# A change to a kernel

A Trainium2 kernel in raw Bass. Each change is traced through the code before it is run; then its result is given, and at the end why.

## The inputs

From the reference program:

~~~python
kernel_name = 'mk_sandwich_d1_jaxref_r8_cf1b76'
~~~

The reference program's inputs, by name, type and shape:

~~~text
L0_attn_x: float32 [16, 256, 256]
L0_attn_W_Q: float32 [16, 256, 128]
L0_attn_W_K: float32 [16, 256, 128]
L0_attn_W_V: float32 [16, 256, 128]
L0_attn_W_O: float32 [16, 128, 256]
L0_attn_b_Q: float32 [16, 128]
L0_attn_b_K: float32 [16, 128]
L0_attn_b_V: float32 [16, 128]
L0_attn_b_O: float32 [256]
L0_ffn_gate_W_packed: int32 [2048, 128]
L0_ffn_gate_scales: float32 [2048, 8]
L0_ffn_up_W_packed: int32 [2048, 128]
L0_ffn_up_scales: float32 [2048, 8]
L0_ffn_down_W_packed: int32 [256, 1024]
L0_ffn_down_scales: float32 [256, 64]
~~~

## The kernel

This version passes the check below. Parts that the changes do not touch are left out, as marked.

~~~python
import concourse.bass as bass
from concourse import mybir
from contextlib import ExitStack
F32 = mybir.dt.float32
F32R = mybir.dt.float32r
I32 = mybir.dt.int32
F16 = mybir.dt.float16
ALU = mybir.AluOpType
ACT = mybir.ActivationFunctionType
P = 128
D = 256
KT = D // P
HEADS = 16
E = 128
SEQ = 256
CHUNK = 512
TT = CHUNK // P
TOKENS = 16 * SEQ
NCH = TOKENS // CHUNK
HG = 4
EPS = 1e-5
MASKED = -100000.0 * float(E) ** 0.5
SCALE = float(E) ** -0.5
MLP = 2048
NT = MLP // P
BLK = 32
PIECES = 3 * NT
GELU_C = 0.7978845608028654
GELU_A = 0.044715
def both(a, b, h):
    return (a, h), (b, h if a == "q" else h + 1)
PAIRS = [both("q", "k", 0), both("q", "k", 1), both("v", "v", 0), both("v", "v", 2),
# ... lines 33 to 38 left out
FIRST_PAIRS = 6
def piece_of_step(n):
    c, j = n // HEADS, n % HEADS
    if c and j in W4_SLOTS:
        piece = (c - 1) * len(W4_SLOTS) + W4_SLOTS.index(j)
        return piece if piece < PIECES else None
    return None
def w4_place(unit):
    q, r = unit // 3, unit % 3
    return 4 * q + 2 * r if r < 2 else 2 * NT + 2 * q
def pairs_of_step(n):
    first = FIRST_PAIRS + 2 * n
    return range(first, min(first + 2, len(PAIRS)))
RAW = 2
FB, UB = 3, 3
W4_SLOTS = [1, 3, 5, 7, 9, 11, 13, 15]
X1_ROOTS, NEXT_ROOTS = 9, 13
class Tally:
    def __init__(self, sem, value=0):
        self.sem, self.value = sem, value
    def add(self, ins, by=1):
        ins.then_inc(self.sem, by)
        self.value += by
        return self.value
def split_count(kind, h):
    return 1 + [(kind, h) in pair for pair in PAIRS].index(True)
STEPS_ALL = NCH * HEADS
def step_plan(n):
    last = STEPS_ALL - 1
# ... lines 68 to 78 left out
    if n % HEADS == HEADS - 2:
        plan += [("xT", 0)]
    if n > 2:
        plan += [("out", n - 3)]
    if n % HEADS == HEADS - 2:
        plan += [("xT", 1)]
    if n > 1:
        plan += [("z", n - 2)]
    plan += [("pT", n - 1), ("scores", n + 1)]
    return plan + values if n % HG == 1 else plan
STEPS = [(n, kind, m) for n in range(STEPS_ALL + 1) for kind, m in step_plan(n)]
def vector_steps():
    for n in range(STEPS_ALL + 1):
        plan = step_plan(n)
        if n > 1 and ("scores", n + 1) in plan:
            plan.remove(("z", n - 2))
            plan.insert(plan.index(("scores", n + 1)) + 1, ("z", n - 2))
        yield from ((n, kind, m) for kind, m in plan)
FULLS = ("q", "k", "v", "z", "xT")
LAST_Z = ("z", STEPS_ALL - 1)
def whole(kind, m):
    return kind == "v" and m % 2 == 1
def full_key(n, kind, m):
    if kind == "xT":
        return (kind, n // HEADS + 1, m)
    if kind == "v":
        return (kind, n // HG, m)
    return (kind, m)
def full_places():
    place = {("xT", 0, 0): 0, ("xT", 0, 1): 1, ("q", 0): 2, ("k", 0): 3}
    gates, late, at = {}, [], len(place)
    for n, kind, m in STEPS:
        if kind == "gu" and m < 2:
            gates[m] = at
            at += 1
        elif kind in FULLS:
            key = full_key(n, kind, m)
            if kind == "z" and n == STEPS_ALL:
                at = place["z", m - 1] + FB
            if whole(kind, m):
                late.append(at)
            place[key] = at
            at += 1
    return place, gates, late
PLACE, GATES, LATE = full_places()
ORDER = {place: i for i, place in enumerate(sorted(PLACE.values()))}
SPLITS = {place: i for i, place in enumerate(sorted(set(PLACE.values()) - set(LATE)))}
COPIES = {place: i for i, place in enumerate(LATE)}
def bank_of(key):
    return PLACE[key] % FB
def nth(key):
    return ORDER[PLACE[key]] + 1
def split(key):
    return SPLITS[PLACE[key]] + 1
def copied(key):
    return COPIES[PLACE[key]] + 1
class Memory:
    def __init__(self, nc, ctx):
        def sb(name, shape, dt=F32):
            return ctx.enter_context(nc.sbuf_tensor(name, shape, dt))
        self.ident = sb("ident", [P, P])
        self.power = sb("power", [P, TT])
        self.stream = sb("stream", [P, TT, D])
# ... lines 142 to 148 left out
        self.x_in = sb("x_in", [P, TT, D])
# ... lines 150 to 183 left out
        self.first_raw = [self.raw[:, 0], self.raw[:, 1],
                          *(self.x_res[:, 2 * i:2 * i + 2, :] for i in range(2)),
                          *(p[:].rearrange("p a u b j -> p (a u b j)")[:, 0:2 * D].rearrange(
                              "p (a d) -> p a d", a=2) for p in self.back)]
        self.given = self.stream[:].rearrange("p (h a) d -> p h (a d)", h=2)
        places = [raw, backs[:].rearrange("p n a u b j -> p (n a u b j)")[:, 0:TT * D]]
        self.given_turned = [v.rearrange("p (a t h j) -> p a t h j", t=TT, h=2, j=BLK)
                             for v in places]
        def bank(name, shape):
            return ctx.enter_context(nc.psum_tensor(name, shape, F32))
# ... lines 194 to 199 left out
    def w4_at(self, part, piece):
        if piece < 2 * HEADS:
            return self.wqk_p[part][:].rearrange("p h m k e -> p (h m) k e")[:, piece:]
        return self.wv_p[part][:, piece - 2 * HEADS:]
    def raw_of(self, n):
        return self.first_raw[n] if n < FIRST_PAIRS else self.raw[:, n % RAW]
    def parts_of(self, pair):
        (kind, h), _ = pair
        if kind == "q":
            return [p[:, h].rearrange("p m k e -> p m (k e)") for p in self.wqk_p]
        if kind == "v":
            return [p[:, h:h + 2].rearrange("p h k e -> p h (k e)") for p in self.wv_p]
        return [p[:, h:h + 2] for p in self.wo_p]
class Signals:
    def __init__(self, nc, ctx):
        def sem(name):
            return ctx.enter_context(nc.semaphore(name))
# ... lines 217 to 224 left out
        self.w4 = sem("w4_dequantised")
        self.w4_hi = sem("w4_hi")
        self.w4_lo = sem("w4_lo")
        self.w4_stored = sem("w4_stored")
        self.w4_all = [sem(f"w4_loaded{q}") for q in range(NT // 2)]
        self.first_x = [sem(f"first_x_loaded{t}") for t in range(TT)]
        self.first_xn = sem("first_xn_ready")
        self.first_xT = sem("first_half_xT_ready")
        self.first_hi = sem("first_half_xT_hi")
        self.x = sem("x_loaded")
        self.xres = sem("x_res_loaded")
        self.res_used = sem("residual_added")
        self.stored = sem("x1_stored")
        self.given = sem("given_turned")
        self.given_sent = sem("turned_given_stored")
        self.given_back = sem("turned_given_back")
        self.var = sem("variance_ready")
        self.rstd = sem("rstd_ready")
        self.xn = sem("xn_ready")
        self.full = sem("full_ready")
        self.hi = sem("full_hi")
        self.lo = sem("full_lo")
        self.late = sem("v_late_copied")
        self.scores = sem("scores_ready")
        self.masked = sem("masked_ready")
# ... lines 250 to 260 left out
        self.pool = sem("pool_chain")
        self.xT = sem("x1nT_ready")
        self.xT_hi = sem("x1nT_hi")
        self.xT_lo = sem("x1nT_lo")
# ... lines 265 to 268 left out
        self.tanh = sem("tanh_ready")
        self.inter = sem("inter_ready")
        self.iT_hi = sem("inter_hi")
        self.iT_lo = sem("inter_lo")
        self.down = sem("down_ready")
        self.down_used = sem("down_evacuated")
        self.last_down = sem("last_down_ready")
        self.last_y = sem("last_y_ready")
        self.y = sem("y_ready")
        self.yres = sem("y_res_loaded")
        self.y_stored = sem("y_stored")
def x1_norm(c):
    return 2 * c + 2
def next_norm(c):
    return 2 * c + 3
def y_norm(c):
    return 2 * NCH + 2 * c + (2 if c < NCH else 1)
def y_next_norm(c):
    return 2 * NCH + 2 * c + 3
def mlp_plan(c, j):
    ahead = [("gu", j + 2)] if c < NCH - 1 or j + 2 < NT else []
    if c == 0 and j < 3:
        ahead = [("gu", 4)] if j == 0 else []
    if c == NCH - 1 and j >= NT - 4:
        ahead = [("gu", NT - 2), ("gu", NT - 1)] if j == NT - 4 else []
    if j == NT - 3:
        return ahead + ([("xT", 0)] if c < NCH - 1 else []) + [("down", j)]
    if j == NT - 2:
        return [("down", j)] + ahead
    return ahead + [("down", j)]
MLP_STEPS = [(c, j, kind, m) for c in range(NCH) for j in range(NT) for kind, m in mlp_plan(c, j)]
def slot(n):
    c, m = n // NT, n % NT
    if c == 0 and m < 4:
        return m % 2
    if c == 0:
        return (m - 2) % 3 if m < NT - 2 else m - NT + 3
    if n == NCH * NT - 1:
        return 0
    return 1 if m == NT - 1 else m % 3
def before_in_slot(n):
    return next((i for i in range(n - 1, -1, -1) if slot(i) == slot(n)), None)
def load_program(sp, mem, s, x_v, w_pairs, biases, words_v, scales_v, w4_v, x1_v, turned_v, given_v, out_v):
    half = TT // 2
    def chunk(view, c):
        return view[:, c * TT:(c + 1) * TT, :]
    def part_of(view, c, i):
        return view[:, c * TT + i * half:c * TT + (i + 1) * half, :]
    def load_w4(unit):
        q, r = unit // 3, unit % 3
        if r < 2:
            sp.wait_ge(s.full, nth(("k", (NCH - 1) * HEADS + 2 * q + r)))
        else:
            sp.wait_ge(s.full, nth(("v", (NCH - 1) * (HEADS // HG) + (2 * q + 1) // HG, TT - 1)))
        sp.wait_ge(s.w4_stored, 32 * PIECES)
        at = w4_place(unit)
        for part in range(2):
            sp.dma_start(mem.w4_at(part, at)[:, 0:2].bitcast(F32),
                         w4_v[part][:, 2 * unit:2 * unit + 2]).then_inc(s.w4_all[q], 16)
    def load_pair(n):
        if n < FIRST_PAIRS:
            sp.dma_start(mem.raw_of(n), w_pairs[n]).then_inc(s.first_w[n], 16)
        else:
            sp.wait_ge(s.w_split, n - RAW + 1 if n >= FIRST_PAIRS + RAW else RAW)
            sp.dma_start(mem.raw_of(n), w_pairs[n]).then_inc(s.w[n % RAW], 16)
    def next_x(c, i):
        if c:
            sp.wait_ge(s.xn, c)
        else:
            sp.wait_ge(s.first_xn, TT)
        if c == NCH - 1:
            sp.wait_ge(s.stored, 32 * (NCH - 2))
        src = part_of(x_v, c + 1, i) if c < NCH - 1 else part_of(x1_v, 0, i)
        sp.dma_start(mem.x_in[:, i * half:(i + 1) * half], src).then_inc(s.x, 16)
    def store_x1(c, i):
        sp.wait_ge(s.res_used, (c - 1) * 2 + i + 1)
        sp.dma_start(part_of(x1_v, c - 1, i),
                     mem.stream[:, i * half:(i + 1) * half]).then_inc(s.stored, 16)
    def load_res(c, i):
        if c:
            sp.wait_ge(s.res_used, c * 2)
        sp.dma_start(mem.x_res[:, i * half:(i + 1) * half], part_of(x_v, c, i)).then_inc(s.xres, 16)
    def w4_load(n):
        if n:
            sp.wait_ge(s.w4, n)
        sp.dma_start(mem.words[:], words_v[:, n * P:(n + 1) * P]).then_inc(s.words, 16)
        sp.dma_start(mem.scale[:], scales_v[:, n * P:(n + 1) * P].unsqueeze(1).broadcast_to(
            [P // 16, 16, P])).then_inc(s.words, 16)
    def w4_store(n):
        sp.wait_ge(s.w4_lo, n + 1)
        for part, src in enumerate((mem.w4_hi[:].bitcast(F32), mem.w4[:])):
            sp.dma_start(w4_v[part][:, n:n + 1], src.unsqueeze(1)).then_inc(s.w4_stored, 16)
    def send(n):
        i = n % 2
        sp.wait_ge(s.turned, 2 * n + 2)
        if n >= 2:
            sp.wait_ge(s.back, 64 * (n - 1))
        sp.dma_start(turned_v[i].rearrange("a i k c -> (a i) k c"),
                     mem.turned[:].rearrange("p k u b j -> p k (u b j)")).then_inc(s.sent, 16)
    def fetch(n):
        i = n % 2
        if n >= 2:
            sp.wait_ge(s.full, nth(("z", n - 2)))
        sp.wait_ge(s.sent, 16 * (n + 1))
        for k in range(4):
            sp.dma_start(mem.back[i][32 * k:32 * k + 32].rearrange("p a u b j -> p a (u b j)"),
                         turned_v[i][:, :, k].rearrange("a i c -> i a c")).then_inc(s.back, 16)
    def turn_given(n):
        view = mem.given_turned[0 if n < NCH - 1 else 1]
        sp.wait_ge(s.given, 2 * n + 2)
        if n:
            sp.wait_ge(s.given_back, 64 * n)
        sp.dma_start(given_v.rearrange("k i a c -> (k i) a c"),
                     view.rearrange("p a t h j -> p a (t h j)")).then_inc(s.given_sent, 16)
        sp.wait_ge(s.given_sent, 16 * (n + 1))
        for a in range(4):
            sp.dma_start(view[32 * a:32 * a + 32].rearrange("p k t h j -> p k (t h j)"),
                         given_v[:, :, a].rearrange("k i c -> i k c")).then_inc(s.given_back, 16)
    for t in range(TT):
        sp.dma_start(mem.x_in[:, t:t + 1], x_v[:, t:t + 1, :]).then_inc(s.first_x[t], 16)
    for n in range(FIRST_PAIRS):
        load_pair(n)
        if n == 1:
            bq, bk, bv, bo = biases
            for dst, src in ((mem.bias_q, bq), (mem.bias_k, bk), (mem.bias_v, bv)):
                sp.dma_start(dst[:], src[:, :]).then_inc(s.bias, 16)
            for i in range(2):
                sp.dma_start(mem.bias_o[:, i:i + 1], bo[i * P:(i + 1) * P].unsqueeze(1)).then_inc(s.bias, 16)
    for n in pairs_of_step(0):
        load_pair(n)
    for n in range(STEPS_ALL):
        c, j = n // HEADS, n % HEADS
        send(n)
        for pair in pairs_of_step(n + 1):
            load_pair(pair)
        fetch(n)
        if c and j == 5:
            turn_given(c - 1)
        if n == HEADS - 1:
            w4_load(0)
        done = piece_of_step(n - 1) if n else None
        if done is not None:
            w4_store(done)
            if done + 1 < PIECES:
                w4_load(done + 1)
        if j in (3, 5):
            next_x(c, (j - 3) // 2)
        elif c and j in (11, 13):
            store_x1(c, (j - 11) // 2)
        elif j == 15:
            load_res(c, 0)
            if c == NCH - 1:
                load_res(c, 1)
        elif c and j == 1:
            load_res(c - 1, 1)
        if c == NCH - 1 and j % HG == 1:
            for unit in (j // 2, j // 2 + 1):
                load_w4(unit)
    for unit in range(HEADS // 2, HEADS - 2):
        load_w4(unit)
    def finish_y(c):
        sp.wait_ge(s.y, c + 1)
        dst = chunk(out_v, c - 1) if c else chunk(x1_v, NCH - 1)
        sp.dma_start(dst, mem.stream[:]).then_inc(s.y_stored, 16)
        sp.dma_start(mem.x_res[:], chunk(x1_v, c)).then_inc(s.yres, 16)
    sp.wait_ge(s.stored, 32 * (NCH - 1))
    for c in range(NCH):
        if c == NCH - 2:
            sp.wait_ge(s.y_stored, 16)
        if c < NCH - 1:
            if c:
                sp.wait_ge(s.xT, c * KT)
            else:
                sp.wait_ge(s.xn, NCH)
            sp.dma_start(mem.x_in[:], chunk(x1_v, c + 1)).then_inc(s.x, 16)
        if c == 0:
            for unit in range(HEADS - 2, PIECES // 2):
                load_w4(unit)
        if c == NCH - 1:
            sp.wait_ge(s.y_stored, 16)
        turn_given(NCH - 1 + c)
        finish_y(c)
    for i in range(2):
        sp.wait_ge(s.last_y, i + 1)
        sp.dma_start(part_of(out_v, NCH - 1, i),
                     mem.stream[:, i * half:(i + 1) * half]).then_inc(s.y_stored, 16)
    sp.wait_ge(s.y_stored, 16 * NCH + 32)
def scalar_program(act, mem, s):
    def full(n, dst, bank, bias=None):
        act.wait_ge(s.full, n)
        if bias is None:
            return act.activation(dst, bank, ACT.Copy)
        return act.activation(dst, bank, ACT.Identity, bias=bias)
    def queries(n, i, bank, bias):
        by_half = bank.rearrange("p (b r e) -> p b r e", r=2, e=P)
        full(n, mem.qT[i][0][:], by_half[:, :, 1, :], bias)
        act.activation(mem.q_early[i][:], by_half[:, :, 0, :], ACT.Identity,
                       bias=bias).then_inc(s.hi, 1)
    def keys(n, i, bank, bias):
        by_half = bank.rearrange("p (b r e) -> p b r e", r=2, e=P)
        full(n, mem.kT[i][0][:], bank, bias)
        act.activation(mem.k_early[i][:], by_half[:, :, 0, :], ACT.Identity,
                       bias=bias).then_inc(s.hi, 1)
    def exps(u, i, b):
        act.wait_ge(s.masked, u + 1)
        pr, nmax, sums = mem.probs[b], mem.nmax[i][b], mem.sums[i][:, 2 * b:2 * b + 2]
        act.activation(pr[:, 0:P], pr[:, 0:P], ACT.Exp, bias=nmax[:, 0:1],
                       scale=-1.0, accum_out=sums[:, 0:1])
        act.activation(pr[:, P:384], pr[:, P:384], ACT.Exp, bias=nmax[:, 1:2],
                       scale=-1.0, accum_out=sums[:, 1:2]).then_inc(s.exp, 1)
    def w4_hi(n):
        act.wait_ge(s.w4, n + 1)
        if n:
            act.wait_ge(s.w4_stored, n * 32)
        act.activation(mem.w4_hi[:], mem.w4[:], ACT.Copy).then_inc(s.w4_hi, 1)
    def square(n, j):
        act.wait_ge(s.gate, n + 1)
        act.activation(mem.th[j % 2], mem.gbank[slot(n)][:], ACT.Square).then_inc(s.sq, 1)
    def tanh(n, j):
        act.wait_ge(s.arg, n + 1)
        act.activation(mem.th[j % 2], mem.th[j % 2], ACT.Tanh,
                       scale=GELU_C * GELU_A).then_inc(s.tanh, 1)
    def inter_hi(n, j):
        act.wait_ge(s.inter, n + 1)
        act.activation(mem.iT[j % 4][0], mem.act_v[j % 2], ACT.Copy).then_inc(s.iT_hi, 1)
    def weights_hi(n):
        if n < FIRST_PAIRS:
            act.wait_ge(s.first_w[n], 16)
        else:
            act.wait_ge(s.w[n % RAW], 16 * ((n - FIRST_PAIRS) // RAW + 1))
        act.activation(mem.parts_of(PAIRS[n])[0], mem.raw_of(n), ACT.Copy).then_inc(s.w_hi, 1)
    weights_hi(0)
    act.wait_ge(s.first_xT, 1)
    for kt in range(KT):
        act.activation(mem.xnT[0][:, kt, 0:SEQ], mem.ubank[kt][:, 0:SEQ],
                       ACT.Copy).then_inc(s.first_hi, 1)
    weights_hi(1)
    for kt in range(KT):
        key = ("xT", 0, kt)
        full(nth(key), mem.xnT[0][:, kt, SEQ:], mem.fbank[bank_of(key)][:, 0:SEQ]).then_inc(s.hi, 1)
    for n in range(2, FIRST_PAIRS):
        weights_hi(n)
    act.wait_ge(s.bias, 80)
    queries(nth(("q", 0)), 0, mem.fbank[bank_of(("q", 0))][:], mem.bias_q[:, 0:1])
    keys(nth(("k", 0)), 0, mem.fbank[bank_of(("k", 0))][:], mem.bias_k[:, 0:1])
    for n, kind, m in STEPS:
        c, j, h = n // HEADS, n % HEADS, m % HEADS
        if kind in FULLS:
            key = full_key(n, kind, m)
            count, bank = nth(key), mem.fbank[bank_of(key)][:]
            if kind == "q":
                queries(count, h % 2, bank, mem.bias_q[:, h:h + 1])
# ... lines 521 to 527 left out
            elif whole(kind, m):
                full(count, mem.v_late[:, m // 2, :], bank).then_inc(s.late, 1)
            elif kind == "v":
                full(count, mem.v[0][:, m // 2, :], bank).then_inc(s.hi, 1)
            elif kind == "z":
                full(count, mem.zT[0][:], bank, mem.bias_v[:, h:h + 1]).then_inc(s.hi, 1)
            else:
                full(count, mem.xnT[0][:, m, :], bank).then_inc(s.hi, 1)
        elif kind == "pT":
            act.wait_ge(s.back, 64 * (m + 1))
            act.activation(mem.pT[0][:].rearrange("p u b (a j) -> p (u b) a j", j=32),
                           mem.back[m % 2][:, :, 0:2].rearrange("p a u b j -> p (u b) a j"),
                           ACT.Copy).then_inc(s.pT_hi, 1)
        elif kind == "scores":
            for b in range(2):
                exps(2 * m + b, h % 2, b)
        elif kind == "out" and h == HEADS - 1:
            act.wait_ge(s.out, m // HEADS + 1)
            for i in range(2):
                last = act.activation(mem.given[:, i], mem.columns[i], ACT.Identity,
                                      bias=mem.bias_o[:, i:i + 1])
            last.then_inc(s.out_used, 1)
        elif kind == "gu":
            square(m, m)
            if m:
                inter_hi(m - 1, m - 1)
            tanh(m, m)
    act.wait_ge(s.w4_stored, PIECES * 32)
    act.wait_ge(s.words, PIECES * 32)
    for c, j, kind, m in MLP_STEPS:
        n = c * NT + m
        if kind == "xT":
            for kt in range(KT):
                act.wait_ge(s.xT, c * KT + kt + 1)
                act.activation(mem.xnT[0][:, kt, :], (mem.gbank, mem.hbank)[kt][0][:],
                               ACT.Copy).then_inc(s.xT_hi, 1)
        elif kind == "gu":
            square(n, m)
            inter_hi(n - 1, m - 1)
            tanh(n, m)
        elif m == NT - 1 and c == NCH - 1:
            inter_hi(n, m)
        elif m == NT - 1:
# ... lines 571 to 575 left out
def tensor_program(nc, pe, mem, s):
    def three(out, a, b, start, stop, skip=False):
        nc.tensor.matmul(out, a[0], b[0], start=start, stop=False, skip_group_check=skip)
        nc.tensor.matmul(out, a[0], b[1], start=False, stop=False, skip_group_check=skip)
        return nc.tensor.matmul(out, a[1], b[0], start=False, stop=stop, skip_group_check=skip)
    def bank_free(place):
        before = place - FB
        if before in COPIES:
            pe.wait_ge(s.late, COPIES[before] + 1)
        elif before >= 0:
            pe.wait_ge(s.lo, SPLITS[before] + 1)
    def project(bank, h, which):
        for kt in range(KT):
            last = three(bank[:], [p[:, h, which, kt, :] for p in mem.wqk_p],
                         [p[:, kt, :] for p in mem.xnT], kt == 0, kt == KT - 1)
        last.then_inc(s.full, 1)
    def transpose_x(src, kt, bank):
        for t in range(TT):
            last = nc.tensor.transpose(bank[:, t * P:(t + 1) * P], src[:, t, kt:D:KT], mem.ident[:])
        return last
    def scores(u, i, b):
        bank, o = mem.ubank[u % UB], b * SEQ
        nc.tensor.matmul(bank[:, 0:P], mem.q_early[i][:, b, :], mem.k_early[i][:, b, :],
                         start=True, stop=True)
        three(bank[:, P:384], [p[:, b, :] for p in mem.qT[i]],
              [p[:, o:o + SEQ] for p in mem.kT[i]], True, True).then_inc(s.scores, 1)
    def gate_up(n):
        i = n % NT
        if n < NT and i % 2 == 0:
            pe.wait_ge(s.w4_all[i // 2], 96)
        for up, banks in ((0, mem.gbank), (1, mem.hbank)):
            for kt in range(KT):
                piece = w4_place(3 * (i // 2) + i % 2) + up
                last = three(banks[slot(n)][:], [mem.w4_at(p, piece)[:, 0, kt, :] for p in range(2)],
                             [p[:, kt, :] for p in mem.xnT], kt == 0, kt == KT - 1)
            last.then_inc(s.up if up else s.gate, 1)
    pe.wait_ge(s.const, 3)
    for t in range(TT):
        pe.wait_ge(s.first_xn, t + 1)
        for kt in range(KT):
            bank = mem.ubank[kt] if t < 2 else mem.fbank[bank_of(("xT", 0, kt))]
            last = nc.tensor.transpose(bank[:, t % 2 * P:(t % 2 + 1) * P],
                                       mem.stream[:, t, kt:D:KT], mem.ident[:])
            if t == TT - 1:
                last.then_inc(s.full, 1)
        if t == 1:
            last.then_inc(s.first_xT, 1)
    pe.wait_ge(s.lo, KT)
    pe.wait_ge(s.w_split, split_count("k", 0))
    for m, kind in enumerate("qk"):
# ... lines 626 to 628 left out
    for n, kind, m in STEPS:
        c, j, h = n // HEADS, n % HEADS, m % HEADS
        if kind in FULLS:
            key = full_key(n, kind, m)
            bank = mem.fbank[bank_of(key)]
            bank_free(PLACE[key])
        if kind in ("q", "k"):
            if kind == "q" and m < HEADS:
                pe.wait_ge(s.w_split, split_count("k", m))
            if kind == "q" and h == 0:
                pe.wait_ge(s.lo, split(("xT", m // HEADS, KT - 1)))
            project(bank, h, 0 if kind == "q" else 1)
        elif kind == "xT":
            if m == 0:
                pe.wait_ge(s.xn, c + 1)
            transpose_x(mem.stream, m, bank).then_inc(s.full, 1)
        elif kind == "v":
            first = j // HG * HG
            if m == 0 and c == 0:
                pe.wait_ge(s.w_split, split_count("v", first + HG - 1))
            for kt in range(KT):
                last = three(bank[:].rearrange("p (h e) -> p h e", h=HG),
                             [p[:, kt, m * P:(m + 1) * P] for p in mem.xnT],
                             [p[:, first:first + HG, kt, :] for p in mem.wv_p],
                             kt == 0, kt == KT - 1)
            last.then_inc(s.full, 1)
        elif kind == "scores":
            pe.wait_ge(s.lo, split(("k", m)))
# ... lines 657 to 661 left out
        elif kind == "z":
# ... lines 663 to 667 left out
            for b in range(2):
# ... lines 669 to 672 left out
                last = nc.tensor.matmul(bank[:, o + P:o + SEQ].rearrange("p (a j) -> p a j", j=32),
                                        mem.v_late[:, b, e0:e0 + E], mem.back[m % 2][:, :, 2, b, :],
                                        start=False, stop=True)
            last.then_inc(s.full, 1)
        elif kind == "out":
            pe.wait_ge(s.lo, split(("z", m)))
            if h == 0 and m:
                pe.wait_ge(s.out_used, m // HEADS)
            if m < HEADS:
# ... lines 682 to 687 left out
        elif kind == "gu":
            if m == 0:
                pe.wait_ge(s.lo, split(("xT", NCH, KT - 1)))
            if m < 2:
                bank_free(GATES[m])
# ... lines 693 to 696 left out
    for c, j, kind, m in MLP_STEPS:
        n = c * NT + m
        if kind == "xT":
            pe.wait_ge(s.inter, c * NT + NT - 3)
            pe.wait_ge(s.xn, NCH + 1 + c)
            for kt in range(KT):
                transpose_x(mem.x_in, kt, (mem.gbank, mem.hbank)[kt][0]).then_inc(s.xT, 1)
        elif kind == "gu":
            ahead = c * NT + m
# ... lines 706 to 708 left out
            elif m == NT:
                pe.wait_ge(s.xT_lo, c * KT + KT)
            else:
                pe.wait_ge(s.inter, before_in_slot(ahead) + 1)
# ... lines 713 to 733 left out
def vector_program(dve, mem, s):
    chain = Tally(s.dve)
    xn, x_in, x_res = mem.stream, mem.x_in, mem.x_res
    def after(ins):
        chain.add(ins)
        dve.wait_ge(s.dve, chain.value)
    def full(n, dst, hi, bank, bias=None):
        dve.wait_ge(s.hi, n)
        if bias is None:
            ins = dve.tensor_tensor(dst, bank, hi.bitcast(F32), ALU.subtract)
        else:
            ins = dve.scalar_tensor_tensor(dst, bank, bias, hi.bitcast(F32), ALU.add, ALU.subtract)
        ins.then_inc(s.lo, 1)
    def queries(n, i, bank, bias):
        full(n, mem.qT[i][1][:], mem.qT[i][0][:],
             bank.rearrange("p (b r e) -> p b r e", r=2, e=P)[:, :, 1, :], bias)
    def mask_scores(u, i, b):
        bank, pr, nmax = mem.ubank[u % UB], mem.probs[b], mem.nmax[i][b]
        dve.wait_ge(s.scores, u + 1)
        if u >= 2:
            dve.wait_ge(s.turned, u - 1)
        for lo, hi, part, mask in ((0, P, 0, mem.mask[:, P:SEQ]), (P, 384, 1, mem.mask[:])):
            last = dve.tensor_tensor_reduce(
                out=pr[:, lo:hi], in0=bank[:, lo:hi], in1=mask, scale=-SCALE, scalar=3.0e38,
                op0=ALU.add, op1=ALU.min, accum_out=nmax[:, part:part + 1])
        last.then_inc(s.masked, 1)
    def invert_sums(n, i):
        for b in range(2):
            dve.wait_ge(s.exp, 2 * n + b + 1)
            dve.reciprocal(mem.rsum[i][:, 2 * b:2 * b + 2],
                           mem.sums[i][:, 2 * b:2 * b + 2]).then_inc(s.rsum, 1)
    def stats_of(src, t):
        for i in (t, t + 1):
            last = dve.bn_stats(mem.stats[:, i, :], src[:, i, :])
        after(last)
    def moments():
        for t in range(TT):
            last = dve.bn_aggr(mem.mv[:, t, :], mem.stats[:, t, :])
        last.then_inc(s.var, 1)
    def standardise(dst, src, t):
        for i in (t, t + 1):
            last = dve.tensor_scalar(dst[:, i, :], src[:, i, :], mem.mv[:, i, 0:1],
                                     mem.rstd[:, i:i + 1], ALU.subtract, ALU.mult)
        return last
    def turn_given(n, i):
        view = mem.given_turned[0 if n < NCH - 1 else 1]
        if i == 0 and n == 0:
            dve.wait_ge(s.w_split, len(PAIRS))
        dve.transpose(view[:, :, :, i, :].rearrange("p a t j -> p t a j"),
                      mem.given[:, i].rearrange("p (t a i) -> p t a i", t=TT, i=BLK)
                      ).then_inc(s.given, 1)
    def given_stats(n, t):
        dve.wait_ge(s.given_back, 64 * (n + 1))
        view = mem.given_turned[0 if n < NCH - 1 else 1]
        for i in (t, t + 1):
            last = dve.bn_stats(mem.stats[:, i, :], view[:, :, i].rearrange("p k h j -> p k (h j)"))
        after(last)
    def given_standard(n, t):
        view = mem.given_turned[0 if n < NCH - 1 else 1]
        for i in (t, t + 1):
            last = dve.tensor_scalar(mem.stream[:, i, :].rearrange("p (h k j) -> p h k j", h=2, j=BLK),
                                     view[:, :, i].rearrange("p k h j -> p h k j"),
                                     mem.mv[:, i, 0:1], mem.rstd[:, i:i + 1],
                                     ALU.subtract, ALU.mult)
        after(last)
    def finish_x1(part, c):
        if part in (-2, -1):
            dve.wait_ge(s.out_used, c)
            turn_given(c - 1, part + 2)
        elif part in (0, 1):
            given_stats(c - 1, 2 * part)
        elif part == 2:
            moments()
        elif part in (3, 4):
            dve.wait_ge(s.rstd, x1_norm(c))
            given_standard(c - 1, 2 * (part - 3))
        else:
            t = 2 * (part - 5)
            dve.wait_ge(s.xres, c * 32)
            dve.tensor_tensor(xn[:, t:t + 2, :], xn[:, t:t + 2, :], x_res[:, t:t + 2, :],
                              ALU.add).then_inc(s.res_used, 1)
    def norm_next_x(part, c):
        if part in (0, 1):
            dve.wait_ge(s.x, c * 32 + 32)
            stats_of(x_in, 2 * part)
        elif part == 2:
            moments()
        else:
            dve.wait_ge(s.rstd, next_norm(c))
            if c:
                dve.wait_ge(s.stored, c * 32)
            last = standardise(xn, x_in, 2 * (part - 3))
            if part == 4:
                last.then_inc(s.xn, 1)
    def spread(n):
        dve.wait_ge(s.words, n * 32 + 32)
        if n:
            dve.wait_ge(s.w4, n)
        after(dve.tensor_scalar(mem.spread[:], mem.words[:], 0xF0, 12, ALU.bitwise_and,
                                ALU.logical_shift_left))
        after(dve.scalar_tensor_tensor(mem.spread[:], mem.words[:], 0xF, mem.spread[:],
                                       ALU.bitwise_and, ALU.bitwise_or))
        dve.tensor_scalar(mem.words[:], mem.spread[:], 0x80008, 12, ALU.bitwise_and,
                          ALU.logical_shift_left)
        after(dve.tensor_scalar(mem.spread[:], mem.spread[:], 0x70007, 9, ALU.bitwise_and,
                                ALU.logical_shift_left))
        dve.tensor_tensor(mem.spread[:], mem.spread[:], mem.words[:],
                          ALU.bitwise_or).then_inc(s.spread, 1)
    X1_AT = {(3, "sum"): (-2,), (4, "sum"): (-1,), (6, "sum"): (0,), (8, "sum"): (1, 2),
             (9, "end"): (3, 4, 5, 6)}
    NEXT_AT = {(10, "sum"): (0,), (12, "sum"): (1, 2), (13, "end"): (3, 4)}
    def extra(c, j, place):
        for part in X1_AT.get((j, place), ()) if c else ():
            finish_x1(part, c)
        for part in NEXT_AT.get((j, place), ()):
            norm_next_x(part, c)
        piece = piece_of_step(c * HEADS + j)
        if piece is not None and place == ("end" if j % HG == 1 else "sum"):
            spread(piece)
    def argument(n, j):
        dve.wait_ge(s.sq, n + 1)
        dve.scalar_tensor_tensor(mem.th[j % 2], mem.th[j % 2], 1.0 / GELU_A,
                                 mem.gbank[slot(n)][:], ALU.add, ALU.mult).then_inc(s.arg, 1)
    def gated(n, j):
        dve.wait_ge(s.tanh, n + 1)
        act_v = mem.act_v[j % 2]
        after(dve.scalar_tensor_tensor(act_v, mem.th[j % 2], 1.0, mem.gbank[slot(n)][:],
                                       ALU.add, ALU.mult))
        dve.wait_ge(s.up, n + 1)
        dve.scalar_tensor_tensor(act_v, act_v, 0.5, mem.hbank[slot(n)][:],
                                 ALU.mult, ALU.mult).then_inc(s.inter, 1)
    def half_moments(i):
        for t in (2 * i, 2 * i + 1):
            last = dve.bn_aggr(mem.mv[:, t, :], mem.stats[:, t, :])
        last.then_inc(s.var, 1)
    for i in range(2):
        for t in (2 * i, 2 * i + 1):
            dve.wait_ge(s.first_x[t], 16)
            last = dve.bn_stats(mem.stats[:, t, :], x_in[:, t, :])
        after(last)
        half_moments(i)
    for t in range(TT):
        dve.wait_ge(s.rstd, t // 2 + 1)
        dve.tensor_scalar(xn[:, t, :], x_in[:, t, :], mem.mv[:, t, 0:1], mem.rstd[:, t:t + 1],
                          ALU.subtract, ALU.mult).then_inc(s.first_xn, 1)
    for kt in range(KT):
        dve.wait_ge(s.first_hi, kt + 1)
        dve.tensor_tensor(mem.xnT[1][:, kt, 0:SEQ], mem.ubank[kt][:, 0:SEQ],
                          mem.xnT[0][:, kt, 0:SEQ].bitcast(F32), ALU.subtract)
    for kt in range(KT):
        key = ("xT", 0, kt)
        full(split(key), mem.xnT[1][:, kt, SEQ:], mem.xnT[0][:, kt, SEQ:],
             mem.fbank[bank_of(key)][:, 0:SEQ])
    dve.wait_ge(s.bias, 80)
    queries(split(("q", 0)), 0, mem.fbank[bank_of(("q", 0))][:], mem.bias_q[:, 0:1])
    full(split(("k", 0)), mem.kT[0][1][:], mem.kT[0][0][:], mem.fbank[bank_of(("k", 0))][:],
         mem.bias_k[:, 0:1])
    dve.wait_ge(s.const, 3)
    for n, kind, m in vector_steps():
        c, j, h = n // HEADS, n % HEADS, m % HEADS
        if kind in FULLS:
            key = full_key(n, kind, m)
            if whole(kind, m):
                if m == TT - 1:
                    extra(c, j, "end")
                continue
            count, bank = split(key), mem.fbank[bank_of(key)][:]
            if kind == "q":
                queries(count, h % 2, bank, mem.bias_q[:, h:h + 1])
            elif kind == "k":
                full(count, mem.kT[h % 2][1][:], mem.kT[h % 2][0][:], bank, mem.bias_k[:, h:h + 1])
            elif kind == "v":
                full(count, mem.v[1][:, m // 2, :], mem.v[0][:, m // 2, :], bank)
            elif kind == "z":
                full(count, mem.zT[1][:], mem.zT[0][:], bank, mem.bias_v[:, h:h + 1])
                if n < STEPS_ALL - 1:
                    invert_sums(n + 1, (n + 1) % 2)
                    extra(c, j, "sum")
            else:
                full(count, mem.xnT[1][:, m, :], mem.xnT[0][:, m, :], bank)
        elif kind == "T":
            for b in range(2):
                dve.wait_ge(s.probs, 2 * m + b + 1)
                if m and b == 0:
                    dve.wait_ge(s.sent, 16 * m)
                dve.transpose(mem.turned[:, :, :, b, :].rearrange("p k u j -> p u k j"),
# ... lines 920 to 926 left out
        elif kind == "gu":
            argument(m, m)
            if m:
                if m > 1:
                    dve.wait_ge(s.iT_lo, m - 1)
                gated(m, m)
        elif kind == "out" and m == STEPS_ALL - 4:
            dve.wait_ge(s.turned, 2 * STEPS_ALL)
            gated(0, 0)
    y = mem.stream
    def finish_y(part, c):
        if part == -1:
            if c:
                dve.wait_ge(s.down_used, c)
            else:
                dve.wait_ge(s.out_used, NCH)
            for i in range(2):
                turn_given(NCH - 1 + c, i)
        elif part in (0, 1):
            given_stats(NCH - 1 + c, 2 * part)
            if part == 1:
                moments()
        elif part in (2, 3):
            dve.wait_ge(s.rstd, y_norm(c))
            given_standard(NCH - 1 + c, 2 * (part - 2))
        else:
            t = 2 * (part - 4)
            if c:
                dve.wait_ge(s.yres, c * 16)
            else:
                dve.wait_ge(s.xres, NCH * 32)
            last = dve.tensor_tensor(y[:, t:t + 2, :], y[:, t:t + 2, :], x_res[:, t:t + 2, :],
                                     ALU.add)
            if part == 5:
                last.then_inc(s.y, 1)
    def norm_next_y(part, c):
        if part in (0, 1):
            dve.wait_ge(s.x, NCH * 32 + (c + 1) * 16)
            stats_of(x_in, 2 * part)
            if part == 1:
                moments()
        elif part in (2, 3):
            dve.wait_ge(s.rstd, y_next_norm(c))
            last = standardise(x_in, x_in, 2 * (part - 2))
            if part == 3:
                last.then_inc(s.xn, 1)
    def between(c, m, j):
        if c == 0:
            for part in {4: (-1,), 7: (0, 1), 8: (2, 3), 9: (4, 5)}.get(m, ()):
                finish_y(part, c)
        else:
            for part in {0: (-1,), 2: (0, 1), 3: (2,), 4: (3,), 5: (4,), 6: (5,)}.get(j, ()):
                finish_y(part, c)
        if 7 <= j < 11 and c < NCH - 1:
            norm_next_y(j - 7, c)
    for c, j, kind, m in MLP_STEPS:
        n = c * NT + m
        if kind == "xT":
            for kt in range(KT):
                dve.wait_ge(s.xT_hi, c * KT + kt + 1)
                dve.tensor_tensor(mem.xnT[1][:, kt, :], (mem.gbank, mem.hbank)[kt][0][:],
                                  mem.xnT[0][:, kt, :].bitcast(F32),
                                  ALU.subtract).then_inc(s.xT_lo, 1)
        elif kind == "gu":
            argument(n, m)
            if n >= 2:
                dve.wait_ge(s.iT_lo, n - 1)
# ... lines 994 to 1012 left out
def pool_program(pool, mem, s):
# ... lines 1014 to 1023 left out
    chain = Tally(s.pool, 2)
    def roots(count):
        pool.wait_ge(s.var, count)
        chain.add(pool.tensor_scalar(mem.var_eps[:], mem.mv[:, :, 1], EPS, 1.0, ALU.add, ALU.mult))
        pool.wait_ge(s.pool, chain.value)
        pool.tensor_tensor(mem.rstd[:], mem.var_eps[:], mem.power[:], ALU.pow).then_inc(s.rstd, 1)
    def half_roots(count, i):
        pool.wait_ge(s.var, count)
        tiles = slice(2 * i, 2 * i + 2)
        chain.add(pool.tensor_scalar(mem.var_eps[:, tiles], mem.mv[:, tiles, 1], EPS, 1.0, ALU.add,
                                     ALU.mult))
        pool.wait_ge(s.pool, chain.value)
        pool.tensor_tensor(mem.rstd[:, tiles], mem.var_eps[:, tiles], mem.power[:, tiles],
                           ALU.pow).then_inc(s.rstd, 1)
    def scaled(n):
        pool.wait_ge(s.spread, n + 1)
        if n:
            pool.wait_ge(s.w4_stored, n * 32)
        pair = mem.spread[:].bitcast(F16).rearrange("p (w r) -> p r w", r=2)
        chain.add(pool.tensor_scalar(mem.scale[:], mem.scale[:], 16384.0, 1.0, ALU.mult, ALU.mult))
        pool.wait_ge(s.pool, chain.value)
        for r in range(2):
            last = pool.tensor_tensor(mem.w4[:, r, :], pair[:, r, :], mem.scale[:], ALU.mult)
        last.then_inc(s.w4, 1)
    def w4_lo(n):
        pool.wait_ge(s.w4_hi, n + 1)
        pool.tensor_tensor(mem.w4[:], mem.w4[:], mem.w4_hi[:].bitcast(F32),
                           ALU.subtract).then_inc(s.w4_lo, 1)
    def normalise(n, i):
        for b in range(2):
            pool.wait_ge(s.rsum, 2 * n + b + 1)
            pr = mem.probs[b]
            for lo, hi, part in ((0, P, 0), (P, 384, 1)):
                at = 2 * b + part
                last = pool.tensor_scalar(pr[:, lo:hi], pr[:, lo:hi], mem.rsum[i][:, at:at + 1],
                                          1.0, ALU.mult, ALU.mult)
            last.then_inc(s.probs, 1)
    def weights_lo(n):
        pool.wait_ge(s.w_hi, n + 1)
        hi, lo = mem.parts_of(PAIRS[n])
        pool.tensor_tensor(lo, mem.raw_of(n), hi.bitcast(F32),
                           ALU.subtract).then_inc(s.w_split, 1)
# ... lines 1066 to 1069 left out
    def inter_lo(n, j):
        pool.wait_ge(s.iT_hi, n + 1)
        hi, lo = mem.iT[j % 4]
        pool.tensor_tensor(lo, mem.act_v[j % 2], hi.bitcast(F32),
                           ALU.subtract).then_inc(s.iT_lo, 1)
    for n, kind, m in STEPS:
        c, j = n // HEADS, n % HEADS
        if kind == "T":
            normalise(m, m % 2)
            for pair in pairs_of_step(n):
                weights_lo(pair)
            piece = piece_of_step(n - 1) if n else None
            if piece is not None:
                scaled(piece)
                w4_lo(piece)
            if c and j == X1_ROOTS:
                roots(x1_norm(c))
            if j == NEXT_ROOTS:
                roots(next_norm(c))
        elif kind == "pT":
            pool.wait_ge(s.pT_hi, m + 1)
            hi, lo = mem.pT
            pool.tensor_tensor(lo[:].rearrange("p u b (a j) -> p (u b) a j", j=32),
                               mem.back[m % 2][:, :, 0:2].rearrange("p a u b j -> p (u b) a j"),
                               hi[:].bitcast(F32).rearrange("p u b (a j) -> p (u b) a j", j=32),
                               ALU.subtract).then_inc(s.pT_lo, 1)
        elif kind == "gu" and m:
            inter_lo(m - 1, m - 1)
    for c, j, kind, m in MLP_STEPS:
        if kind == "gu":
            inter_lo(c * NT + m - 1, m - 1)
            if m == (7 if c == 0 else 4):
                roots(y_norm(c))
            elif j == 8 and c < NCH - 1:
                roots(y_next_norm(c))
    inter_lo(NCH * NT - 1, NT - 1)
    for i in range(2):
        half_roots(y_norm(NCH) + i, i)
def block_kernel(nc, x, w_pairs, bq, bk, bv, bo, words, scales, out):
    x_v = x.rearrange("b (t p) d -> p (b t) d", p=P)
    out_v = out.rearrange("b (t p) d -> p (b t) d", p=P)
    x1 = nc.dram_tensor("x1_scratch", (TOKENS, D), F32, kind="Internal").ap()
    x1_v = x1.rearrange("(t p) d -> p t d", p=P)
    w4_v = [nc.dram_tensor(f"w4_{s}_scratch", (P, PIECES, 2, P), F32, kind="Internal").ap()
            for s in ("hi", "lo")]
    turned_v = nc.dram_tensor("turned_scratch", (2, 4, 32, 4, 192), F32, kind="Internal").ap()
    given_v = nc.dram_tensor("given_scratch", (4, 32, 4, TT * 2 * BLK), F32, kind="Internal").ap()
    with ExitStack() as ctx:
        mem, s = Memory(nc, ctx), Signals(nc, ctx)
        block = ctx.enter_context(nc.Block())
        @block.sync
        def _(sp):
            load_program(sp, mem, s, x_v, w_pairs, (bq, bk, bv, bo), words, scales, w4_v, x1_v,
                         turned_v, given_v, out_v)
        @block.scalar
        def _(act):
            scalar_program(act, mem, s)
        @block.tensor
        def _(pe):
            tensor_program(nc, pe, mem, s)
        @block.vector
        def _(dve):
            vector_program(dve, mem, s)
        @block.gpsimd
        def _(pool):
            pool_program(pool, mem, s)
def kernel(**inputs):
# ... lines 1137 to 1143 left out
    for kind in "qkv":
        heads[kind] = heads[kind].reshape(HEADS, P, KT, E)
    pairs = _np.stack([_np.stack([heads[kind][h].reshape(P, D) for kind, h in pair], axis=1)
                       for pair in PAIRS])
    q = NT // 2
    def columns(kind):
        gate, up = (given[f"ffn_{m}_{kind}"].reshape(q, P, 2, -1).transpose(3, 0, 2, 1)
                    for m in ("gate", "up"))
        down = given[f"ffn_down_{kind}"].reshape(2, P, q, -1).transpose(3, 2, 0, 1)
        gate_up = _np.stack([gate, up], axis=3).reshape(gate.shape[0], q, 4, P)
        pieces = _np.concatenate([gate_up, down], axis=2).reshape(gate.shape[0], PIECES * P)
        return _np.concatenate([pieces, pieces[:, :P]], axis=1)
    laid = {
# ... lines 1157 to 1163 left out
    for name, a in laid.items():
        a = _np.ascontiguousarray(a)
        arrays[f"in_{name}"] = a
        aps.append(nc.dram_tensor(f"in_{name}", a.shape, _mybir.dt.from_np(a.dtype),
                                  kind="ExternalInput").ap())
    out = nc.dram_tensor("out_0", (16, SEQ, D), _mybir.dt.float32, kind="ExternalOutput").ap()
# ... lines 1170 to 1173 left out
~~~

## The check

Each version is built for the chip and then run in the instruction-level simulator with its race detector on. The run must end, and the outputs must be finite and agree with the reference within bounds. A version can fail by a data race, a semaphore race, a deadlock, NaN or inf, wrong values, a read of memory that it has not written, or a refusal by the build. The simulator fills memory that was never written with NaN and refuses most reads of bytes that still belong to an earlier tile.

## Change 1, to the kernel above

~~~diff
--- before.py
+++ after.py
@@ -51,8 +51,8 @@
     return range(first, min(first + 2, len(PAIRS)))
 RAW = 2
 FB, UB = 3, 3
-W4_SLOTS = [1, 3, 5, 7, 9, 11, 13, 15]
-X1_ROOTS, NEXT_ROOTS = 9, 13
+W4_SLOTS = [1, 3, 5, 7, 9, 11, 13]
+X1_ROOTS, NEXT_ROOTS, FIRST_NEXT_ROOTS = 10, 2, 6
 class Tally:
     def __init__(self, sem, value=0):
         self.sem, self.value = sem, value
@@ -234,6 +234,7 @@
         self.x = sem("x_loaded")
         self.xres = sem("x_res_loaded")
         self.res_used = sem("residual_added")
+        self.first_stored = sem("first_x1_stored")
         self.stored = sem("x1_stored")
         self.given = sem("given_turned")
         self.given_sent = sem("turned_given_stored")
@@ -278,9 +279,9 @@
         self.yres = sem("y_res_loaded")
         self.y_stored = sem("y_stored")
 def x1_norm(c):
-    return 2 * c + 2
+    return 2 * c + 3
 def next_norm(c):
-    return 2 * c + 3
+    return 2 * c + 2 if c else 3
 def y_norm(c):
     return 2 * NCH + 2 * c + (2 if c < NCH else 1)
 def y_next_norm(c):
@@ -308,6 +309,11 @@
     return 1 if m == NT - 1 else m % 3
 def before_in_slot(n):
     return next((i for i in range(n - 1, -1, -1) if slot(i) == slot(n)), None)
+def stored_chunks(engine, s, chunks):
+    if chunks:
+        engine.wait_ge(s.first_stored, 32)
+    if chunks > 1:
+        engine.wait_ge(s.stored, 32 * (chunks - 1))
 def load_program(sp, mem, s, x_v, w_pairs, biases, words_v, scales_v, w4_v, x1_v, turned_v, given_v, out_v):
     half = TT // 2
     def chunk(view, c):
@@ -333,17 +339,18 @@
             sp.dma_start(mem.raw_of(n), w_pairs[n]).then_inc(s.w[n % RAW], 16)
     def next_x(c, i):
         if c:
-            sp.wait_ge(s.xn, c)
+            sp.wait_ge(s.full, nth(("xT", c, KT - 1)))
         else:
             sp.wait_ge(s.first_xn, TT)
         if c == NCH - 1:
-            sp.wait_ge(s.stored, 32 * (NCH - 2))
+            sp.wait_ge(s.first_stored, 32)
         src = part_of(x_v, c + 1, i) if c < NCH - 1 else part_of(x1_v, 0, i)
         sp.dma_start(mem.x_in[:, i * half:(i + 1) * half], src).then_inc(s.x, 16)
     def store_x1(c, i):
         sp.wait_ge(s.res_used, (c - 1) * 2 + i + 1)
         sp.dma_start(part_of(x1_v, c - 1, i),
-                     mem.stream[:, i * half:(i + 1) * half]).then_inc(s.stored, 16)
+                     mem.stream[:, i * half:(i + 1) * half]
+                     ).then_inc(s.stored if c > 1 else s.first_stored, 16)
     def load_res(c, i):
         if c:
             sp.wait_ge(s.res_used, c * 2)
@@ -402,7 +409,7 @@
         for pair in pairs_of_step(n + 1):
             load_pair(pair)
         fetch(n)
-        if c and j == 5:
+        if c and j == 7:
             turn_given(c - 1)
         if n == HEADS - 1:
             w4_load(0)
@@ -411,11 +418,15 @@
             w4_store(done)
             if done + 1 < PIECES:
                 w4_load(done + 1)
-        if j in (3, 5):
-            next_x(c, (j - 3) // 2)
-        elif c and j in (11, 13):
-            store_x1(c, (j - 11) // 2)
+        if c == 0 and j == 3:
+            for i in range(2):
+                next_x(c, i)
+        elif c and j == 14:
+            for i in range(2):
+                store_x1(c, i)
         elif j == 15:
+            for i in range(2) if c < NCH - 1 else ():
+                next_x(c + 1, i)
             load_res(c, 0)
             if c == NCH - 1:
                 load_res(c, 1)
@@ -431,7 +442,7 @@
         dst = chunk(out_v, c - 1) if c else chunk(x1_v, NCH - 1)
         sp.dma_start(dst, mem.stream[:]).then_inc(s.y_stored, 16)
         sp.dma_start(mem.x_res[:], chunk(x1_v, c)).then_inc(s.yres, 16)
-    sp.wait_ge(s.stored, 32 * (NCH - 1))
+    stored_chunks(sp, s, NCH - 1)
     for c in range(NCH):
         if c == NCH - 2:
             sp.wait_ge(s.y_stored, 16)
@@ -439,7 +450,7 @@
             if c:
                 sp.wait_ge(s.xT, c * KT)
             else:
-                sp.wait_ge(s.xn, NCH)
+                sp.wait_ge(s.full, nth(("xT", NCH, KT - 1)))
             sp.dma_start(mem.x_in[:], chunk(x1_v, c + 1)).then_inc(s.x, 16)
         if c == 0:
             for unit in range(HEADS - 2, PIECES // 2):
@@ -543,6 +554,7 @@
                 exps(2 * m + b, h % 2, b)
         elif kind == "out" and h == HEADS - 1:
             act.wait_ge(s.out, m // HEADS + 1)
+            stored_chunks(act, s, m // HEADS)
             for i in range(2):
                 last = act.activation(mem.given[:, i], mem.columns[i], ACT.Identity,
                                       bias=mem.bias_o[:, i:i + 1])
@@ -641,7 +653,7 @@
         elif kind == "xT":
             if m == 0:
                 pe.wait_ge(s.xn, c + 1)
-            transpose_x(mem.stream, m, bank).then_inc(s.full, 1)
+            transpose_x(mem.x_in, m, bank).then_inc(s.full, 1)
         elif kind == "v":
             first = j // HG * HG
             if m == 0 and c == 0:
@@ -820,9 +832,7 @@
             moments()
         else:
             dve.wait_ge(s.rstd, next_norm(c))
-            if c:
-                dve.wait_ge(s.stored, c * 32)
-            last = standardise(xn, x_in, 2 * (part - 3))
+            last = standardise(x_in, x_in, 2 * (part - 3))
             if part == 4:
                 last.then_inc(s.xn, 1)
     def spread(n):
@@ -839,14 +849,15 @@
                                 ALU.logical_shift_left))
         dve.tensor_tensor(mem.spread[:], mem.spread[:], mem.words[:],
                           ALU.bitwise_or).then_inc(s.spread, 1)
-    X1_AT = {(3, "sum"): (-2,), (4, "sum"): (-1,), (6, "sum"): (0,), (8, "sum"): (1, 2),
-             (9, "end"): (3, 4, 5, 6)}
-    NEXT_AT = {(10, "sum"): (0,), (12, "sum"): (1, 2), (13, "end"): (3, 4)}
+    X1_AT = {(4, "sum"): (-2,), (6, "sum"): (-1,), (8, "sum"): (0,), (9, "mid"): (1, 2),
+             (10, "sum"): (3,), (12, "sum"): (4,), (13, "mid"): (5, 6)}
+    NEXT_AT = {(0, "sum"): (0,), (1, "mid"): (1, 2), (2, "sum"): (3,), (5, "mid"): (4,)}
+    FIRST_NEXT_AT = {(5, "mid"): (0,), (5, "end"): (1, 2), (6, "sum"): (3,), (8, "sum"): (4,)}
     def extra(c, j, place):
+        for part in (NEXT_AT if c else FIRST_NEXT_AT).get((j, place), ()):
+            norm_next_x(part, c)
         for part in X1_AT.get((j, place), ()) if c else ():
             finish_x1(part, c)
-        for part in NEXT_AT.get((j, place), ()):
-            norm_next_x(part, c)
         piece = piece_of_step(c * HEADS + j)
         if piece is not None and place == ("end" if j % HG == 1 else "sum"):
             spread(piece)
@@ -894,8 +905,7 @@
         if kind in FULLS:
             key = full_key(n, kind, m)
             if whole(kind, m):
-                if m == TT - 1:
-                    extra(c, j, "end")
+                extra(c, j, "end" if m == TT - 1 else "mid")
                 continue
             count, bank = split(key), mem.fbank[bank_of(key)][:]
             if kind == "q":
@@ -972,13 +982,15 @@
                 last.then_inc(s.xn, 1)
     def between(c, m, j):
         if c == 0:
-            for part in {4: (-1,), 7: (0, 1), 8: (2, 3), 9: (4, 5)}.get(m, ()):
+            for part in {4: (-1,), 8: (0, 1), 9: (2, 3), 10: (4, 5)}.get(m, ()):
                 finish_y(part, c)
         else:
             for part in {0: (-1,), 2: (0, 1), 3: (2,), 4: (3,), 5: (4,), 6: (5,)}.get(j, ()):
                 finish_y(part, c)
-        if 7 <= j < 11 and c < NCH - 1:
-            norm_next_y(j - 7, c)
+        first = 7 if c else 9
+        if j in (first, first + 1) and c < NCH - 1:
+            for part in (0, 1):
+                norm_next_y(2 * (j - first) + part, c)
     for c, j, kind, m in MLP_STEPS:
         n = c * NT + m
         if kind == "xT":
@@ -1082,10 +1094,10 @@
             if piece is not None:
                 scaled(piece)
                 w4_lo(piece)
+            if j == (NEXT_ROOTS if c else FIRST_NEXT_ROOTS):
+                roots(next_norm(c))
             if c and j == X1_ROOTS:
                 roots(x1_norm(c))
-            if j == NEXT_ROOTS:
-                roots(next_norm(c))
         elif kind == "pT":
             pool.wait_ge(s.pT_hi, m + 1)
             hi, lo = mem.pT
@@ -1098,9 +1110,9 @@
     for c, j, kind, m in MLP_STEPS:
         if kind == "gu":
             inter_lo(c * NT + m - 1, m - 1)
-            if m == (7 if c == 0 else 4):
+            if m == (8 if c == 0 else 4):
                 roots(y_norm(c))
-            elif j == 8 and c < NCH - 1:
+            elif j == (7 if c else 9) and c < NCH - 1:
                 roots(y_next_norm(c))
     inter_lo(NCH * NT - 1, NT - 1)
     for i in range(2):
~~~

### Trace

1. The diff, hunk by hunk.
   - `W4_SLOTS` loses 15 (seven slots). Roots move to steps 10, 2 and 6.
   - Semaphore `first_stored` is added. `x1_norm` and `next_norm` swap order for c >= 1.
   - `stored_chunks` is a new helper that waits on `first_stored` and `stored`.
   - `next_x` waits on `s.full` of the xT transposes, and its last chunk waits on `first_stored`. `store_x1` picks one of the two semaphores.
   - SP's `turn_given` moves to j=7. The x loads move to j=3 (c=0) and j=15. Both stores move to j=14.
   - The tail of SP uses `stored_chunks` and the xT count.
   - ACT gains `stored_chunks` before it writes `mem.given`.
   - PE transposes `x_in`. DVE standardises `x_in` in place and drops its `stored` wait.
   - The `X1_AT`, `NEXT_AT`, `FIRST_NEXT_AT`, `mid` and `between` tables, and the Pool roots, are rescheduled.

2. Slots of the w4 pieces. The constants are `TOKENS` = 16*256 = 4096 and `NCH` = 4096/512 = 8, with `HEADS` = 16, `NT` = 16 and `PIECES` = 48. `piece = (c - 1) * len(W4_SLOTS) + W4_SLOTS.index(j)`.
   - Before the change: c=1 gave pieces 0..7, c=6 gave 40..47, and c=7 gave None.
   - After: c=1 gives 0..6 at j=1,3,...,13, c=2 gives 7..13, c=6 gives 35..41, and c=7 gives 42..47 at j=1,3,5,7,9,11. At j=13 the value is 48, hence None.
   - All 48 pieces are still produced, so none is lost. The last six have moved into the last attention chunk.

3. Who needs all the pieces, and when? `load_w4` holds `sp.wait_ge(s.w4_stored, 32 * PIECES)`, which is 1536. It is untouched by the diff. SP calls it inside the step loop: `if c == NCH - 1 and j % HG == 1: for unit in (j // 2, j // 2 + 1)`. With HG=4 the first call is at c=7, j=1, n=113, for unit 0.
   - The only printed increments of `w4_stored` are the two DMAs of `w4_store`, 16 each and 32 per piece. They are issued by the same SP program from `done = piece_of_step(n - 1)`.
   - `load_program` is printed whole, and no other engine issues these stores in the printed lines.

4. The last trips on SP. At n=110 (c=6, j=14), `piece_of_step(109)` is piece 41, so it is stored and `w4_load(42)` is issued. At n=111 and n=112 `done` is None (j=14 and j=15). At n=113 `done = piece_of_step(112)` has j=0, so None again. SP then reaches `load_w4(0)`.
   - Its first wait, `full` at `nth(("k", 112))`, concerns a projection near that step.
   - Its second wait wants 1536, and the most that can have arrived is 42*32 = 1344.
   - Piece 42 would be stored by SP at n=114, after this wait. Nothing behind a blocked wait in SP's program is issued, so 1536 can never be reached. SP stops for ever.

5. Could another engine complete those stores, or could the old version have had the same shape? The stores are SP's alone. In the old schedule piece 47 is made at n=96+15=111 and stored by SP at n=112, one step before the wait at n=113. The old count is exactly 48*32 = 1536. The removed slot therefore breaks precisely this one-step margin.

6. What stops next? SP no longer issues `send(114)`, so ACT's `act.wait_ge(s.back, 64 * (m + 1))` for m=114 never passes and the `pT` chain on PE, ACT and Pool stops. The run cannot end.

7. Does something fail earlier, in the rescheduled norms? The `rstd` counts after two half roots are as follows.
   - c=0 next gives 3. c=1 next gives 4 and x1 gives 5. c=7 gives 16 and 17. `y_norm(0)` = 18 and `y_next_norm(0)` = 19.
   - The DVE moments sit at (5,end), (1,mid) and (9,mid). Pool roots sit at T of steps 6, 2 and 10, in the same order. The counts agree. `half_roots` or its calls at the start are partly left out, but the count of 2 fits both versions.
   - `mv` and `rstd` are last used by next part 4 at (5,mid), ahead of the x1 moments at (9,mid). x1 part 4 at (12,sum) is ahead of the next moments at (1,mid) of the following chunk.

8. Is `x_in` overwritten while PE reads it? `next_x(c + 1, i)` at j=15 waits `s.full` for `("xT", c + 1, 1)`, the second transpose group made at n%16=14. The increment is on that group's last transpose, and the Trainium skill says matmuls start and complete in program order, so both groups have read `x_in`. DVE's in-place writes precede `s.xn`, which PE awaited. `s.x` gains 32 per chunk, and `c * 32 + 32` is the full count. No race appears.

9. Is `stream` overwritten before `store_x1` has read it, now that DVE's `stored` wait is gone? For c=2, DVE part 3 follows part -2, which waits `out_used` 2. ACT raises that only after `stored_chunks(act, s, 1)`, which is `first_stored` 32. For c=3 it adds `stored` 32. The route is transitive through ACT and closes. For c=1 the initial stream reads by PE ended before `full` was consumed.

10. Is the split of the two store semaphores sound? Chunk 0 puts 2*16 on `first_stored`, and chunks 1 to 6 put 32 each on `stored`. `next_x(7, i)` reads chunk 0 of x1 after 32, a full count. Stores of chunk c wait on ACT through `out_used`, so two chunks do not share a partial `stored` count ahead of a waiter.

11. Do stores at j=14 block SP on something that needs SP? They wait `res_used` 2c, raised by DVE at (13,mid). DVE there needs `given_back` (SP j=7, whose `given` comes from (6,sum)) and `xres` 32c, loaded at j=15 and j=1. All are earlier in SP's order.

12. Weighing. The norm, store and `x_in` moves close on the printed lines. The w4 schedule does not: SP at n=113 waits for 1536 with at most 1344 ever issued, on every schedule, because the missing stores follow in its own program. The forecast is a deadlock.

Verdict before the run: it deadlocks (chance of passing: 2 in 100).

### Result

The version deadlocked.

~~~text
DeadlockException: Deadlock detected!
simulate(): machine quiescent with 36 timeline(s) still parked — deadlock:
  core 0 I-11204: parked on SemWait { wait: SyncWait { sync_type: semaphore, id: 146, ant_name: Some("full_lo"), wait_mode: sem_ge_imm, wait_value: Some(422), wait_reg: None }, receive_overhead_ns: 29 }
  core 0 I-1528: parked on SemWait { wait: SyncWait { sync_type: semaphore, id: 117, ant_name: Some("w4_stored"), wait_mode: sem_ge_imm, wait_value: Some(1536), wait_reg: None }, receive_overhead_ns: 0 }
  core 0 I-18268: parked on SemWait { wait: SyncWait { sync_type: semaphore, id: 154, ant_name: Some("turned_stored"), wait_mode: sem_ge_imm, wait_value: Some(1840), wait_reg: None }, receive_overhead_ns: 7 }
[cut]
~~~

## Trying a fix

Step 4 found it: I-1528 is the `w4_stored` wait for 1536 at n=113, where seven `W4_SLOTS` allow 1344. The repair must supply all 48 stores before it if the guard stays; restoring slot 15 does, and leaves the guard and the moved norms alone. The message is cut.

~~~diff
--- before.py
+++ after.py
@@ -52,5 +52,5 @@
 RAW = 2
 FB, UB = 3, 3
-W4_SLOTS = [1, 3, 5, 7, 9, 11, 13]
+W4_SLOTS = [1, 3, 5, 7, 9, 11, 13, 15]
 X1_ROOTS, NEXT_ROOTS, FIRST_NEXT_ROOTS = 10, 2, 6
 class Tally:
~~~

With eight slots, piece 47 belongs to step 111 and `w4_store(47)` is issued at n=112, so 48 * 32 = 1536 can arrive before the wait at n=113. Slot 15 now shares its SP step with `next_x` and `load_res`, but `next_x` waits only for transposes of step 14, so no cycle appears. The remaining risk is a fault in the moved norms, or in left-out aliases, that the deadlock hid; the traced counts and orders make it small. Chance of passing: 88 in 100.

The patched version passed the check.

The run confirms that eight slots end the deadlock; it was not run on a chip. The patch cures the fault but gives up the seven-slot spacing; another repair, not tried here, would move the `load_w4` calls behind the store of piece 47, which seven slots put at n=124. Two forecast claims are false: `done = piece_of_step(n - 1)` puts slot 15's store at the next j=0, not beside `next_x`, and "only" misses the `first_stored` wait of `next_x(7, i)`.

## Why change 1 failed

The deciding rule comes from the code: one in-order program waits for increments that only its own later instructions make. A chip would hang too. Before the change, eight slots per chunk put the last piece's store ahead of the first `load_w4` in SP's program, so the wait for the total had all its increments issued in front of it.

The trace in hindsight. The forecast was right. Step 4 decided it, with step 3 establishing that SP alone issues the stores. Step 5 rightly names what protected the original kernel. Step 6's knock-on through `send(114)` fits the printed wait for `turned_stored`, though the message does not print ACT's wait on `back`.

Step 7 rested in part on left-out Pool lines for the calls of the initial half roots. The deadlock by itself settles none of steps 7 to 11; the patched version keeps those reschedulings and passes the check, which supports them in the simulator.

To carry over. When work is spread over fewer slots per chunk, recompute the step at which its last item is stored, and compare it with the first wait for the total, above all where the same engine program holds both the wait and the stores.
